# A change to a kernel

A Trainium2 kernel in raw Bass. Each change is traced through the code before it is run; then its result is given, and at the end why.

## The inputs

The reference program's inputs, by name, type and shape:

~~~text
x: float32 [8, 256, 256]
cond_1024: float32 [8, 256]
ctx_1024: float32 [8, 256, 256]
L0_xcond_q_mu: float32 [1, 1, 256]
L0_xcond_q_logsig: float32 [1, 1, 256]
L0_xcond_lnkv_g: float32 [256]
L0_xcond_lnkv_b: float32 [256]
L0_xcond_lnq_g: float32 [256]
L0_xcond_lnq_b: float32 [256]
L0_xcond_lnm_g: float32 [256]
L0_xcond_lnm_b: float32 [256]
L0_xcond_lnp_g: float32 [256]
L0_xcond_lnp_b: float32 [256]
L0_xcond_wk: float32 [256, 256]
L0_xcond_bk: float32 [256]
L0_xcond_wv: float32 [256, 256]
L0_xcond_bv: float32 [256]
L0_xcond_wq: float32 [256, 256]
L0_xcond_bq: float32 [256]
L0_xcond_wu: float32 [256, 256]
L0_xcond_bu: float32 [256]
L0_xcond_w1: float32 [256, 256]
L0_xcond_b1: float32 [256]
L0_xcond_w2: float32 [256, 256]
L0_xcond_b2: float32 [256]
L0_ffn_W_fc: float32 [1024, 256]
L0_ffn_ln_w: float32 [1024]
L0_ffn_ln_b: float32 [1024]
L0_ffn_W_proj: float32 [256, 1024]
~~~

## The kernel

This version passes the check below. Parts that the changes do not touch are left out, as marked.

~~~python
from contextlib import ExitStack
import concourse.bass as bass
from concourse import mybir
F32 = mybir.dt.float32
F16 = mybir.dt.float16
ALU = mybir.AluOpType
ACT = mybir.ActivationFunctionType
AX = mybir.AxisListType
B, N, K, D, H = 8, 256, 256, 256, 1024
ROUNDS = 3
P = 128
C2 = D // P
J2 = N // P
HT = H // P
HALF = 512
LOGIT_SCALE = float(D) ** 0.5
EPS_ATTN = 1e-8
LN_EPS = 1e-5
EPS_TERNARY = 1e-6
STEPS = 2 * B
LEAD = 6
CHUNK = 2 * H * D // P // (ROUNDS - 1) // B
RING = 2
COL = {name: C2 * i for i, name in enumerate(
    ["lnkv_g", "lnkv_b", "lnq_g", "lnm_g", "lnm_b", "bk", "bv", "b1"])}
COL_LNB = C2 * len(COL)
NCOL = COL_LNB + HT
ROW = {name: D * i for i, name in enumerate(["bu", "q_mu", "q_logsig", "lnp_g", "lnp_b", "b2"])}
ROWS_EARLY = 3 * D
ROW_LNW = D * len(ROW)
ROW_COND = ROW_LNW + H
NROW = ROW_COND + B * D
def build(nc, x, ctx_in, w_nat, w_tr, w_fc_t, w_proj_t, cols, rows, out):
    with ExitStack() as stack:
        def sb(name, shape, dt=F32):
            return stack.enter_context(nc.sbuf_tensor(name, [P] + shape, dt))
        def sem(name):
            return stack.enter_context(nc.semaphore(name))
        ps_t = [stack.enter_context(nc.psum_tensor(f"ps_t{i}", [P, HALF], F32)) for i in range(2)]
        ps_mid = [stack.enter_context(nc.psum_tensor(f"ps_mid{i}", [P, HALF], F32)) for i in range(2)]
        ps_low = [stack.enter_context(nc.psum_tensor(f"ps_low{i}", [P, 2, HALF], F32)) for i in range(2)]
        X = sb("X", [B, J2, D])
        S = sb("S", [B, J2, D])
        Y = sb("Y", [B, J2, D])
        XH = sb("XH", [B, J2, D])
        KT = sb("KT", [B, C2, N])
        V = sb("V", [B, J2, D + 2])
        XT = sb("XT", [2, C2, K])
        PR = sb("PR", [4, J2, K])
        GT = sb("GT", [4, C2, K])
        wn = sb("wn", [5, C2, D])
        wt = sb("wt", [3, C2, D])
        Wkq = sb("Wkq", [C2, D])
        Wvu = sb("Wvu", [C2, D])
        wf = sb("wf", [2 * H * D // P])
        w3 = sb("w3", [2 * H * D // P], F16)
        below = sb("below", [CHUNK])
        colv = sb("colv", [NCOL])
        rowv = sb("rowv", [NROW])
        vbias = sb("vbias", [J2, D])
        lnb_out = sb("lnb_out", [J2, D])
        ident = sb("ident", [P])
        ones = sb("ones", [P])
        bcol = sb("bcol", [C2, P])
        lnbh = sb("lnbh", [HT], F16)
        lnbl = sb("lnbl", [HT], F16)
        lnb_row = sb("lnb_row", [D])
        ckv = sb("ckv", [4, 1])
        kgain = sb("kgain", [C2])
        kbias = sb("kbias", [C2])
        b1fold = sb("b1fold", [C2])
        absum = sb("absum", [2])
        thr = sb("thr", [2, 2])
        nmax = sb("nmax", [B, J2])
        rsum = sb("rsum", [B, J2])
        rinv = sb("rinv", [B, J2])
        cinv = sb("cinv", [B, J2, 1])
        mhalf = sb("mhalf", [J2])
        cond_row = rowv[:, ROW_COND:].rearrange("p (b d) -> p b d", b=B)
        def row(name):
            return rowv[:, ROW[name]:ROW[name] + D]
        def col(name, c):
            return colv[:, COL[name] + c:COL[name] + c + 1]
        WK, WV, WU, W1, W2 = range(5)
        TK, TQ, TV = range(3)
# ... lines 86 to 89 left out
        GC = KT[:, :, :, :].rearrange("p b c n -> p (b c n)")[:, 2 * H:4 * H].rearrange("p (r h) -> p r h", r=2)
        XR = PR[:, 0:2]
        vf = V[:, :, :, :].rearrange("p b j d -> p (b j d)")
        def halves(at, n):
            return vf[:, at:at + n // 2].bitcast(F16)
# ... lines 95 to 177 left out
            def __init__(self, name, slots, used, per_item):
                self.slots = slots
                self.used, self.per_item = used, per_item
                self.st = sb(f"{name}_st", [slots, J2, 6])
                self.mv = sb(f"{name}_mv", [slots, J2, 2])
                self.ve = sb(f"{name}_ve", [slots, J2])
                self.nm = sb(f"{name}_nm", [slots, J2])
                self.ab = sb(f"{name}_ab", [slots, 2, J2])
                self.stats_done = sem(f"{name}_stats_done")
                self.moments = sem(f"{name}_moments")
                self.chain = sem(f"{name}_chain")
                self.coef = sem(f"{name}_coef")
# ... lines 190 to 195 left out
        def flat(t, b):
            return t[:, b].rearrange("p j d -> p (j d)")
        def early(n):
            return isinstance(n, int) and n < 2
        def pairs(eng, step, start=0, lo=1, hi=B // 2 - 1):
            for b in range(start, 2 * lo):
                step(b, b % 2, b, None)
            with eng.Fori(lo, hi) as i:
                for u in range(2):
                    step(2 * i + u, u, None, None)
            for b in range(2 * hi, B):
                step(b, b % 2, None, b)
        def in_rounds(eng, step):
            for s in range(LEAD):
                step(0, s, False)
            with eng.Fori(0, ROUNDS - 1) as t:
                for s in range(LEAD, STEPS + LEAD):
                    step(t, s, False)
            for s in range(LEAD, STEPS + LEAD):
                step(ROUNDS - 1, s, True)
        def item(t, s, lag, last):
            i = s - lag
            if i < 0 or (last and i >= STEPS):
                return None
            return t + (i // STEPS), (i // B) % 2, i % B
        def ring(t, half, b):
            return t * STEPS + (B + half * B + b)
        T_FFN = B + ROUNDS * STEPS
        FFN_STEP = STEPS + 1
        def bn_rows(dve, ln, at, tiles):
            dve.sem_inc(dve_held, 1)
            for j in range(J2):
                dve.bn_stats(ln.st[:, at, j], tiles[:, j]).then_inc(ln.stats_done, 1)
        def bn_sum(dve, ln, n, at):
            if ln.slots == 2 and not early(n):
                dve.wait_ge(ln.coef, n - 1)
            dve.wait_ge(ln.stats_done, J2 * n + J2)
            dve.sem_inc(dve_held, 1)
            for j in range(J2):
                dve.bn_aggr(ln.mv[:, at, j], ln.st[:, at, j]).then_inc(ln.moments, 1)
        def ln_coef(pool, ln, n, at, shift=True):
            if ln.slots == 2 and not early(n):
                pool.wait_ge(ln.used, (n - 1) * ln.per_item)
            pool.wait_ge(ln.moments, J2 * n + J2)
            pool.sem_inc(pool_held, 1)
            pool.tensor_scalar(ln.ve[:, at], ln.mv[:, at, :, 1], LN_EPS, None, ALU.add).then_inc(ln.chain, 1)
            if not shift:
                pool.wait_ge(ln.chain, n + 1)
                pool.tensor_tensor(ln.ab[:, at, 0], ln.ve[:, at], mhalf[:], ALU.pow).then_inc(ln.coef, 1)
                return
            pool.tensor_scalar(ln.nm[:, at], ln.mv[:, at, :, 0], -1.0, None, ALU.mult).then_inc(ln.chain, 1)
            pool.wait_ge(ln.chain, n * 3 + 2)
            pool.tensor_tensor(ln.ab[:, at, 0], ln.ve[:, at], mhalf[:], ALU.pow).then_inc(ln.chain, 1)
            pool.wait_ge(ln.chain, n * 3 + 3)
            pool.tensor_tensor(ln.ab[:, at, 1], ln.nm[:, at], ln.ab[:, at, 0], ALU.mult).then_inc(ln.coef, 1)
        def ln_apply(act, ln, n, at, src, dst, ready):
            act.wait_ge(ln.coef, n + 1)
            for j in range(J2):
                last = act.activation(dst[:, j], src[:, j], ACT.Identity,
                                      bias=ln.ab[:, at, 1, j:j + 1], scale=ln.ab[:, at, 0, j:j + 1])
            last.then_inc(ready, 1)
        def centre_gain(dve, ln, n, at, src, dst, gain, done):
            dve.wait_ge(ln.moments, J2 * n + J2)
            for j in range(J2):
                dve.scalar_tensor_tensor(out=dst[:, j], in0=src[:, j], scalar=ln.mv[:, at, j, 0:1], in1=gain,
                                         op0=ALU.subtract, op1=ALU.mult).then_inc(done, 1)
        def rstd_shift(dve, ln, n, at, src, dst, shift, done, ready):
            dve.wait_ge(ln.coef, n + 1)
            dve.wait_ge(done, J2 * n + J2)
            for j in range(J2):
                dve.scalar_tensor_tensor(out=dst[:, j], in0=src[:, j], scalar=ln.ab[:, at, 0, j:j + 1], in1=shift,
                                         op0=ALU.mult, op1=ALU.add).then_inc(ready, 1)
        def blocks_t(pe, dst, src):
            for c in range(C2):
                for j in range(J2):
                    last = pe.transpose(dst[:, c * K + j * P:c * K + (j + 1) * P],
                                        src[:, j, c * P:(c + 1) * P], ident[:])
            last.then_inc(t_ready, 1)
        def product(pe, dst, lhs_t, rhs, n=D):
            for m in range(2):
                for c in range(2):
                    last = pe.matmul(dst(m), lhs_t[:, c, m * P:(m + 1) * P], rhs[:, c, 0:n],
                                     start=(c == 0), stop=(c == 1))
            return last
        def side(ps):
            return lambda m: ps[:, m * D:(m + 1) * D]
        def copy_xt(act, s, u):
            act.wait_ge(t_ready, s + 1)
            act.wait_ge(mid_ready, s + 1)
            act.activation(XT[:, u].rearrange("p c k -> p (c k)"), ps_t[u][:], ACT.Copy).then_inc(t_copied, 1)
        FOLD_CK, FOLD_CV, FOLD_KQ, FOLD_K, FOLD_V, FOLD_ALL = 1, 2, 4, 8, 12, 15
        TERN_ALL = (ROUNDS - 1) * B
# ... lines 288 to 306 left out
        def _(pool):
            pool.memset(ident[:], 0.0).then_inc(consts, 1)
            pool.memset(ones[:], 1.0).then_inc(consts, 1)
            pool.memset(mhalf[:], -0.5).then_inc(consts, 1)
            pool.memset(V[:, :, :, D:D + 1], 1.0).then_inc(consts, 1)
            pool.wait_ge(consts, 1)
            pool.affine_select(out=ident[:], in_=ident[:], compare_op=ALU.not_equal, fill=1.0, base=0,
                               pattern=[[-1, P]], channel_multiplier=1).then_inc(consts, 1)
            pool.wait_ge(consts, 5)
            def prologue(b, u, first, last):
                if last is None:
                    ln_coef(pool, lnc, b + 2, u)
                if first is None or first >= 1:
                    ln_coef(pool, lni, b - 1, 1 - u)
                if last is None or last < B - 1:
                    ln_coef(pool, lnx, b + 1, 1 - u, shift=False)
            ln_coef(pool, lnc, 0, 0)
            ln_coef(pool, lnc, 1, 1)
            ln_coef(pool, lnx, 0, 0, shift=False)
            pairs(pool, prologue)
            ln_coef(pool, lni, B - 1, 1)
            def rstd_g(r, rt):
                if not early(r):
                    pool.wait_ge(o_done, r - 1)
                pool.wait_ge(sq_done, 2 * r + 2)
                pool.sem_inc(pool_held, 1)
                pool.tensor_scalar(grstd[:, rt, 0:1], qsum[:, rt, 0:1], qsum[:, rt, 1:2], H * LN_EPS,
                                   ALU.add, ALU.add).then_inc(g_chain, 1)
                pool.wait_ge(g_chain, 2 * r + 1)
                pool.tensor_tensor(grstd[:, rt, 1:2], grstd[:, rt, 0:1], mhalf[:, 0:1], ALU.pow).then_inc(g_chain, 1)
                pool.wait_ge(g_chain, 2 * r + 2)
                pool.sem_inc(pool_held, 1)
                pool.tensor_scalar(grstd[:, rt, 2:3], grstd[:, rt, 1:2], float(H) ** 0.5, None, ALU.mult)\
                    .then_inc(grstd_ready, 1)
            def ffn(b, u, rt, last=None):
                if rt == 0:
                    rstd_g(2 * b - 1, 1)
                else:
                    if last is None:
                        ln_coef(pool, lnf, b + 2, u, shift=False)
                    rstd_g(2 * b, 0)
                    pool.wait_ge(xf_ready, 2 * b + 2)
                    pool.sem_inc(pool_held, 1)
                    pool.tensor_tensor(flat(X, b), flat(X, b), lnb_out[:].rearrange("p j d -> p (j d)"),
                                       ALU.add).then_inc(x1_shifted, 1)
            def into_ffn(s):
                if (b := s - LEAD) < B:
                    for j in range(J2):
                        pool.tensor_tensor(X[:, b, j], X[:, b, j], row("lnp_b"), ALU.add).then_inc(x_shifted, 1)
                if s in (STEPS - 2, STEPS):
                    k = (s - STEPS + 2) // 2
                    ln_coef(pool, lnf, k, k, shift=False)
                if s == FFN_STEP + 1:
                    pool.wait_ge(lnb_copied, 3)
                    ffn(0, 0, 1)
            def rounds(t, s, last):
                if s == 0:
                    pool.wait_ge(rows_in, 16)
                    for b in range(B):
                        pool.tensor_tensor(cond_row[:, b], cond_row[:, b], row("b2"), ALU.add).then_inc(c_ready, 1)
                    pool.wait_ge(c_ready, B)
                if last:
                    into_ffn(s)
                if it := item(t, s, -3, last):
                    r, half, b = it
                    if half == 0 and s + 3 >= STEPS:
                        ln_coef(pool, lnq, (r - 1) * B + b, b)
                if it := item(t, s, 3, last):
                    r, half, b = it
                    ln_coef(pool, lnp if half else lnm, r * B + b, b)
                if it := item(t, s, 4, last):
                    r, half, b = it
                    if half == 0:
                        pool.wait_ge(xm_ready, r * B + (b + 1))
                        for j in range(J2):
                            pool.tensor_tensor(S[:, b, j], S[:, b, j], cond_row[:, b], ALU.add)\
                                .then_inc(s_shifted, 1)
                    else:
                        pool.wait_ge(p_scaled, r * (J2 * B) + (J2 * b + J2))
                        if last:
                            pool.wait_ge(x_shifted, J2 * b + J2)
                            for j in range(J2):
                                pool.tensor_tensor(X[:, b, j], X[:, b, j], XH[:, b, j], ALU.add)\
                                    .then_inc(x1_ready, 1)
                        else:
                            for j in range(J2):
                                pool.tensor_tensor(Y[:, b, j], XH[:, b, j], row("lnp_b"), ALU.add)\
                                    .then_inc(y_ready, 1)
            in_rounds(pool, rounds)
            def both(b, u, first, last):
                ffn(b, u, 0, last)
                ffn(b, u, 1, last)
            pairs(pool, both, start=1)
            rstd_g(2 * B - 1, 1)
        @block.scalar
        def _(act):
            def load(dst, src, s):
                act.dma_start(dst, src).then_inc(s, 16)
            load(wn[:, WK].rearrange("p c d -> p (c d)"), w_nat[0], wkq_in)
            load(colv[:], cols, cols_in)
            load(wt[:, TK:TQ + 1].rearrange("p w c d -> p w (c d)"), w_tr[0:2].rearrange("w p n -> p w n"), wkq_in)
            load(wn[:, WV:WU + 1].rearrange("p w c d -> p w (c d)"), w_nat[1:3].rearrange("w p n -> p w n"), wvu_in)
            load(wt[:, TV].rearrange("p c d -> p (c d)"), w_tr[2], wvu_in)
            load(rowv[:, 0:ROWS_EARLY], rows[0:ROWS_EARLY].rearrange("(a n) -> a n", a=1)
                 .broadcast_to([P, ROWS_EARLY]), bu_in)
            act.sem_inc(t_copied, RING)
            act.sem_inc(mid_read, 2 * RING)
            ln_apply(act, lnc, 0, 0, S[:, 0], XR[:, 0], xc_ready)
            act.wait_ge(bu_in, 16)
            act.activation(row("q_logsig"), row("q_logsig"), ACT.Exp).then_inc(sig_ready, 1)
            copy_xt(act, 0, 0)
            ln_apply(act, lnc, 1, 1, S[:, 1], XR[:, 1], xc_ready)
            def prologue(b, u, first, last):
                if last is None or last < B - 1:
                    copy_xt(act, b + 1, 1 - u)
                if last is None:
                    ln_apply(act, lnc, b + 2, u, S[:, b + 2], XR[:, u], xc_ready)
                act.wait_ge(w_fold, FOLD_K)
                act.wait_ge(mid_ready, b + (1 + RING))
                for c in range(C2):
                    act.activation(KT[:, b, c], ps_mid[u][:, c * N:(c + 1) * N], ACT.Identity,
                                   bias=kbias[:, c:c + 1], scale=kgain[:, c:c + 1]).then_inc(mid_read, 1)
                if first is None or first >= 1:
                    ln_apply(act, lni, b - 1, 1 - u, Y[:, b - 1], XH[:, b - 1], xq_ready)
            pairs(act, prologue)
            ln_apply(act, lni, B - 1, 1, Y[:, B - 1], XH[:, B - 1], xq_ready)
            def copy_high(b, u):
                act.wait_ge(t_ready, b + (T_FFN + 1))
                if not early(b):
                    act.wait_ge(f1_ready, 4 * b - 4)
                act.activation(XTh[:, u].rearrange("p c k -> p (c k)"), ps_t[0][:], ACT.Copy).then_inc(xth_ready, 1)
            def gelu_half(r, rt, h):
                act.wait_ge(f1_ready, 2 * r + (h + 1))
                if not early(r):
                    act.wait_ge(gc_done, 2 * r - 2)
                act.activation(Gf[:, rt, h * HALF:(h + 1) * HALF], ps_mid[h][:], ACT.Gelu,
                               accum_out=gsum[:, rt, h:h + 1]).then_inc(gelu_done, 1)
            def square_half(r, rt, h):
                act.wait_ge(gneg_ready, r + 1)
                if not early(r):
                    act.wait_ge(grstd_ready, r - 1)
                act.activation(flat(XH, 2 * rt + h), Gf[:, rt, h * HALF:(h + 1) * HALF], ACT.Square, bias=gneg[:, rt:rt + 1],
                               accum_out=qsum[:, rt, h:h + 1]).then_inc(sq_done, 1)
            def high_half(r, rt, h):
                act.wait_ge(tg_ready, 2 * r + (h + 1))
                if not early(r):
                    act.wait_ge(o_ready, r - 1)
                act.activation(GTh[:, rt, 4 * h:4 * h + 4].rearrange("p t k -> p (t k)"), ps_low[rt][:, h],
                               ACT.Copy).then_inc(gth_ready, 1)
            def ffn(b, u, rt, last=None):
                r = 2 * b + rt
                gelu_half(r, rt, 0)
                gelu_half(r, rt, 1)
                if not (isinstance(r, int) and r == 0):
                    high_half(r - 1, 1 - rt, 0)
                    high_half(r - 1, 1 - rt, 1)
                square_half(r, rt, 0)
                square_half(r, rt, 1)
                if rt == 0 and (last is None or last < B - 1):
                    copy_high(b + 1, 1 - u)
            def into_ffn(s):
                if s == STEPS:
                    copy_high(0, 0)
                if s in (FFN_STEP, FFN_STEP + 1):
                    ffn(0, 0, s - FFN_STEP)
            def rounds(t, s, last):
                if it := item(t, s, 0, last):
                    r, half, b = it
                    copy_xt(act, ring(r, half, b), b % 2)
                if s in (1, 2) and isinstance(t, int) and t == 0 and not last:
                    act.wait_ge(ffn_in, 32)
                    raw = wf[:, (s - 1) * C2 * H:s * C2 * H]
                    act.activation(w3[:, (s - 1) * C2 * H:s * C2 * H], raw, ACT.Abs,
                                   accum_out=absum[:, s - 1:s]).then_inc(mag_ready, 1)
                if it := item(t, s, -2, last):
                    r, half, b = it
                    if half == 0 and s + 2 >= STEPS:
                        ln_apply(act, lnq, (r - 1) * B + b, b, Y[:, b], XH[:, b], xq_ready)
                if it := item(t, s, 4, last):
                    r, half, b = it
                    if half == 0:
                        ln_apply(act, lnm, r * B + b, b, S[:, b], XH[:, b], xm_ready)
                    else:
                        ln_apply(act, lnp, r * B + b, b, S[:, b], XH[:, b], xp_ready)
                if it := item(t, s, 1, last):
                    r, half, b = it
                    n = ring(r, half, b)
                    dst = PR if half == 0 else GT
                    if half == 0:
                        act.wait_ge(max_ready, r * B + (b + 1))
                    else:
                        act.wait_ge(mid_ready, n + (1 + RING))
                    if b >= 4:
                        act.wait_ge(low_ready, n - 4 + 1)
                    for j in range(2):
                        src = ps_mid[b % 2][:, j * K:(j + 1) * K]
                        if half == 0:
                            act.activation(dst[:, b % 4, j], src, ACT.Exp, bias=nmax[:, b, j:j + 1],
                                           accum_out=rsum[:, b, j:j + 1]).then_inc(mid_read, 1)
                        else:
                            act.activation(dst[:, b % 4, j], src, ACT.Gelu, bias=b1fold[:, j:j + 1])\
                               .then_inc(mid_read, 1)
                if last:
                    into_ffn(s)
            in_rounds(act, rounds)
            def both(b, u, first, last):
                ffn(b, u, 0, last)
                ffn(b, u, 1, last)
            pairs(act, both, start=1)
            for h in range(2):
                high_half(2 * B - 1, 1, h)
        @block.vector
        def _(dve):
            dve.sem_inc(low_read, 2 * RING)
            def rows_c(b, u):
                dve.wait_ge(ctx_in_sem[u], 8 * b + (16 - 8 * u))
                bn_rows(dve, lnc, u, S[:, b])
            def rows_x(b, u):
                dve.wait_ge(x_in_sem[u], 8 * b + (16 - 8 * u))
                bn_rows(dve, lnx, u, X[:, b])
            def rows_y(b, u):
                dve.wait_ge(y_ready, J2 * b + J2)
                bn_rows(dve, lni, u, Y[:, b])
            rows_c(0, 0)
            bn_sum(dve, lnc, 0, 0)
            dve.wait_ge(cols_in, 16)
            dve.wait_ge(w_prod, 1)
            dve.tensor_tensor(ckv[:, 0:2, 0], ps_low[0][:, 0, 0:2], colv[:, COL["bk"]:COL["bk"] + 2],
                              ALU.add).then_inc(w_fold, 1)
            rows_c(1, 1)
            rows_x(0, 0)
            bn_sum(dve, lnc, 1, 1)
            bn_sum(dve, lnx, 0, 0)
            dve.wait_ge(w_prod, 3)
            dve.tensor_tensor(ckv[:, 2:4, 0], ps_low[0][:, 1, 0:2], colv[:, COL["bv"]:COL["bv"] + 2],
                              ALU.add).then_inc(w_fold, 1)
            for c in range(C2):
# ... lines 544 to 564 left out
            def prologue(b, u, first, last):
# ... lines 566 to 578 left out
                dve.wait_ge(low_ready, b + 1)
                if isinstance(b, int) and b == 0:
                    dve.wait_ge(w_fold, FOLD_V)
                dve.tensor_tensor(V[:, b, :, 0:D], ps_low[u][:, 0].rearrange("p (j d) -> p j d", j=J2), vbias[:],
# ... lines 583 to 596 left out
            def stats_f(b, u):
                dve.wait_ge(x1_ready, J2 * b + J2)
                bn_rows(dve, lnf, u, X[:, b])
                bn_sum(dve, lnf, b, u)
            def apply_f(b, u):
                dve.wait_ge(lnf.coef, b + 1)
                if not early(b):
                    dve.wait_ge(t_ready, b + (T_FFN - 1))
                for j in range(J2):
                    dve.tensor_scalar(XR[:, u, j], X[:, b, j], lnf.mv[:, u, j, 0:1], lnf.ab[:, u, 0, j:j + 1],
                                      ALU.subtract, ALU.mult).then_inc(xf_ready, 1)
            def low_parts(b, u):
                dve.wait_ge(xth_ready, b + 1)
                if not early(b):
                    dve.wait_ge(f1_ready, 4 * b - 4)
                dve.tensor_tensor(XTl[:, u].rearrange("p c k -> p (c k)"), ps_t[0][:],
                                  XTh[:, u].rearrange("p c k -> p (c k)"), ALU.subtract).then_inc(xtl_ready, 1)
            def centre(r, rt):
                dve.wait_ge(gelu_done, 2 * r + 2)
                if not early(r):
                    dve.wait_ge(sq_done, 2 * r - 2)
                dve.tensor_scalar(gneg[:, rt:rt + 1], gsum[:, rt, 0:1], gsum[:, rt, 1:2], -1.0 / H,
                                  ALU.add, ALU.mult).then_inc(gneg_ready, 1)
                if not early(r):
                    dve.wait_ge(tg_ready, 2 * r - 2)
                dve.wait_ge(gneg_ready, r + 1)
                for h in range(2):
                    dve.scalar_tensor_tensor(out=GC[:, rt, h * HALF:(h + 1) * HALF],
                                             in0=Gf[:, rt, h * HALF:(h + 1) * HALF], scalar=gneg[:, rt:rt + 1],
                                             in1=rowv[:, ROW_LNW + h * HALF:ROW_LNW + (h + 1) * HALF],
                                             op0=ALU.add, op1=ALU.mult).then_inc(gc_done, 1)
            def low_half(r, rt, h):
                dve.wait_ge(gth_ready, 2 * r + (h + 1))
                if not early(r):
                    dve.wait_ge(o_ready, r - 1)
                dve.tensor_tensor(GTl[:, rt, 4 * h:4 * h + 4].rearrange("p t k -> p (t k)"), ps_low[rt][:, h],
                                  GTh[:, rt, 4 * h:4 * h + 4].rearrange("p t k -> p (t k)"), ALU.subtract)\
                   .then_inc(gtl_ready, 1)
            def result(b, r, rt):
                dve.wait_ge(o_ready, r + 1)
                dve.wait_ge(grstd_ready, r + 1)
                dve.wait_ge(x1_shifted, b + 1)
                dve.scalar_tensor_tensor(out=X[:, b, rt], in0=ps_t[1][:, 0:D], scalar=grstd[:, rt, 2:3],
                                         in1=X[:, b, rt], op0=ALU.mult, op1=ALU.add).then_inc(o_done, 1)
            def ffn(b, u, rt, last=None):
                r = 2 * b + rt
                first = isinstance(b, int) and b == 0
                if rt == 0 and last is None:
                    stats_f(b + 2, u)
                centre(r, rt)
                if not first:
                    result(b - 1, r - 2, rt)
                if rt == 1 or not first:
                    low_half(r - 1, 1 - rt, 0)
                    low_half(r - 1, 1 - rt, 1)
                if rt == 0 and (last is None or last < B - 1):
                    low_parts(b + 1, 1 - u)
                if rt == 1 and last is None:
                    apply_f(b + 2, u)
            def into_ffn(s):
                if s == STEPS - 4:
                    dve.wait_ge(lnb_prod, 1)
                    dve.tensor_copy(lnb_row[0:1, :], ps_low[0][0:1, 1, 0:D]).then_inc(lnb_copied, 1)
                if s == STEPS - 2:
                    dve.wait_ge(lnb_prod, 2)
                    for j in range(J2):
                        dve.tensor_copy(lnb_out[:, j], ps_low[0][:, 1, D:2 * D]).then_inc(lnb_copied, 1)
                if s in (STEPS - 3, STEPS - 1):
                    k = (s - STEPS + 3) // 2
                    stats_f(k, k)
                if s in (STEPS - 2, STEPS):
                    k = (s - STEPS + 2) // 2
                    apply_f(k, k)
                if s == STEPS:
                    low_parts(0, 0)
                if s in (FFN_STEP, FFN_STEP + 1):
                    ffn(0, 0, s - FFN_STEP)
            def rounds(t, s, last):
                head = isinstance(t, int) and not last
                at_q = item(t, s, -3, last)
                at_q = at_q if at_q and at_q[1] == 0 and s + 3 >= STEPS else None
                if it := item(t, s, 2, last):
                    r, half, b = it
                    if half == 0:
                        dve.wait_ge(mid_read, ring(r, half, b) * 2 + (2 + 2 * RING))
                        dve.reciprocal(rinv[:, b], rsum[:, b]).then_inc(rinv_ready, 1)
                if it := item(t, s, 2, last):
                    r, half, b = it
                    if half == 0:
                        dve.wait_ge(rinv_ready, r * B + (b + 1))
                        for j in range(J2):
                            dve.tensor_scalar(PR[:, b % 4, j], PR[:, b % 4, j], rinv[:, b, j:j + 1], EPS_ATTN,
                                              ALU.mult, ALU.add).then_inc(attn_ready, 1)
                if it := item(t, s, 4, last):
                    r, half, b = it
                    if half == 1:
                        dve.wait_ge(xp_ready, r * B + (b + 1))
                        for j in range(J2):
                            dve.tensor_tensor(XH[:, b, j], XH[:, b, j], row("lnp_g"), ALU.mult)\
                               .then_inc(p_scaled, 1)
                if at_q:
                    r, half, b = at_q
                    dve.wait_ge(y_ready, r * (J2 * B) + (J2 * b + J2))
                    bn_rows(dve, lnq, b, Y[:, b])
                if it := item(t, s, 1, last):
                    r, half, b = it
                    if half == 0:
                        dve.wait_ge(mid_ready, ring(r, half, b) + (1 + RING))
                        dve.tensor_reduce(nmax[:, b], ps_mid[b % 2][:].rearrange("p (j k) -> p j k", j=J2), AX.X,
                                          ALU.max, negate=True).then_inc(max_ready, 1)
                if at_q:
                    r, half, b = at_q
                    bn_sum(dve, lnq, (r - 1) * B + b, b)
                chunk = None
                if not head and not last and s % 2 == 0:
                    k = (s - LEAD) // 2
                    chunk = (t * B + k) * CHUNK
                    cut = bass.ds(chunk, CHUNK)
                if it := item(t, s, 3, last):
                    r, half, b = it
                    n = ring(r, half, b)
                    ps = ps_low[b % 2]
                    dve.wait_ge(low_ready, n + 1)
                    if half == 0:
                        dve.reciprocal(cinv[:, b], ps[:, :, D:D + 1]).then_inc(cinv_ready, 1)
                        if chunk is not None:
                            ternary_below(t * B + k, cut)
                        dve.wait_ge(cinv_ready, r * B + (b + 1))
                        for j in range(J2):
                            dve.scalar_tensor_tensor(out=S[:, b, j], in0=ps[:, j, 0:D], scalar=cinv[:, b, j],
                                                     in1=Y[:, b, j], op0=ALU.mult, op1=ALU.add).then_inc(low_read, 1)
                        ln = lnm
                    else:
                        dve.wait_ge(s_shifted, r * (J2 * B) + (J2 * b + J2))
                        dve.tensor_tensor(flat(S, b), ps[:, 0], flat(S, b), ALU.add).then_inc(low_read, 2)
                        if chunk is not None:
                            ternary_below(t * B + k, cut)
                        ln = lnp
                    dve.wait_ge(low_read, 2 * n + (2 + 2 * RING))
                    bn_rows(dve, ln, b, S[:, b])
                    if chunk is not None:
                        ternary_above(t * B + k, cut, (t * B + k))
                    bn_sum(dve, ln, r * B + b, b)
                if head and s == LEAD - 1:
                    dve.tensor_scalar(thr[:, 0], ps_low[0][:, 1, D + 2:D + 4], 1.0 / (H * D), EPS_TERNARY,
                                      ALU.mult, ALU.add).then_inc(thr_ready, 1)
                    dve.wait_ge(thr_ready, 1)
                    dve.tensor_scalar(thr[:, 1], thr[:, 0], -0.5, None, ALU.mult).then_inc(thr_ready, 1)
                    dve.wait_ge(thr_ready, 2)
                    dve.tensor_scalar(thr[:, 0], thr[:, 1], -1.0, None, ALU.mult).then_inc(thr_ready, 1)
                    dve.wait_ge(thr_ready, 3)
                if last:
                    into_ffn(s)
            def ternary_below(n, cut):
                dve.tensor_scalar(below[:], wf[:, cut], thr_now(1, n), None, ALU.is_lt).then_inc(below_ready, 1)
            def ternary_above(n, cut, done):
                dve.wait_ge(below_ready, n + 1)
                dve.scalar_tensor_tensor(out=w3[:, cut], in0=wf[:, cut], scalar=thr_now(0, n), in1=below[:],
                                         op0=ALU.is_gt, op1=ALU.subtract).then_inc(tern_ready, 1)
            def thr_now(sign, n):
                return thr[:, sign, bass.ds(n_pass[0], 1)]
            n_pass = [None]
            def rounds_with_pass(t, s, last):
                n_pass[0] = t
                rounds(t, s, last)
            in_rounds(dve, rounds_with_pass)
            def both(b, u, first, last):
                ffn(b, u, 0, last)
                ffn(b, u, 1, last)
            pairs(dve, both, start=1)
            result(B - 1, 2 * B - 2, 0)
            for h in range(2):
                low_half(2 * B - 1, 1, h)
            result(B - 1, 2 * B - 1, 1)
        @block.tensor
        def _(pe):
            pe.sem_inc(mid_ready, RING)
            pe.wait_ge(wkq_in, 32)
            pe.wait_ge(cols_in, 16)
            def column(dst, w, v):
                for m in range(C2):
                    for c in range(C2):
                        last = pe.matmul(dst[:, m:m + 1], w[:, c, m * P:(m + 1) * P], v(c),
                                         start=(c == 0), stop=(c == C2 - 1))
                return last
            column(ps_low[0][:, 0], wn[:, WK], lambda c: col("lnkv_b", c)).then_inc(w_prod, 1)
            last = product(pe, side(ps_mid[0]), wt[:, TK], wt[:, TQ])
            pe.wait_ge(wvu_in, 32)
            column(ps_low[0][:, 1], wn[:, WV], lambda c: col("lnkv_b", c)).then_inc(w_prod, 2)
            pe.wait_ge(w_fold, FOLD_CK)
            column(ps_low[1][:, 0], wt[:, TQ], lambda c: ckv[:, c]).then_inc(w_prod, 1)
            product(pe, side(ps_mid[1]), wt[:, TV], wn[:, WU]).then_inc(w_prod, 1)
            pe.wait_ge(cv_spread, 2)
            for c in range(C2):
                last = pe.matmul(ps_low[1][:, 1, 0:D], bcol[:, c], wn[:, WU, c], start=(c == 0), stop=(c == C2 - 1))
            last.then_inc(w_prod, 1)
            pe.wait_ge(consts, 5)
            def context_t(b, u):
                pe.wait_ge(xc_ready, b + 1)
                pe.wait_ge(t_copied, b + 1)
                blocks_t(pe, ps_t[u], XR[:, u])
            def keys_values(b, u):
                pe.wait_ge(t_copied, b + (1 + RING))
                if isinstance(b, int) and b == 0:
                    pe.wait_ge(w_fold, FOLD_V)
                pe.wait_ge(low_read, 2 * b + 2)
                product(pe, side(ps_low[u][:, 0]), XT[:, u], Wvu).then_inc(low_ready, 1)
                pe.wait_ge(mid_read, 2 * b + 2)
                product(pe, side(ps_mid[u]), Wkq, XT[:, u]).then_inc(mid_ready, 1)
            context_t(0, 0)
            def prologue(b, u, first, last):
                if last is None or last < B - 1:
                    context_t(b + 1, 1 - u)
                keys_values(b, u)
# ... lines 811 to 814 left out
            def rows_t(b, u):
                pe.wait_ge(xf_ready, 2 * b + 2)
                if isinstance(b, int) and b == 0:
                    pe.wait_ge(t_copied, T_FFN + RING)
                else:
                    pe.wait_ge(xtl_ready, b)
                blocks_t(pe, ps_t[0], XR[:, u])
            def fc(b, u, r, rt):
                if rt == 0:
                    pe.wait_ge(xtl_ready, b + 1)
                for h in range(2):
                    if isinstance(r, int) and r == 0:
                        pe.wait_ge(mid_read, 2 * T_FFN + 2 * RING)
                    else:
                        pe.wait_ge(gelu_done, 2 * r + (h - 1))
                    parts = [(c, part) for c in range(C2) for part in (XTh, XTl)]
# ... lines 831 to 834 left out
            def hidden_t(r, rt):
                for h in range(2):
                    pe.wait_ge(gc_done, 2 * r + (h + 1))
                    if not early(r):
                        pe.wait_ge(gtl_ready, 2 * r + (h - 3))
                    elif h == 0:
# ... lines 841 to 847 left out
            def proj(r, rt):
                pe.wait_ge(gtl_ready, 2 * r + 2)
                if not (isinstance(r, int) and r == 0):
                    pe.wait_ge(o_done, r)
                for k in range(HT):
                    for part in (GTh, GTl):
                        last = pe.matmul(ps_t[1][:, 0:D], part[:, rt, k], WpT[:, k],
                                         start=(k == 0 and part is GTh), stop=(k == HT - 1 and part is GTl))
                last.then_inc(o_ready, 1)
            def ffn(b, u, rt, last=None):
                r = 2 * b + rt
                first = isinstance(b, int) and b == 0
                fc(b, u, r, rt)
                if rt == 1 or not first:
                    hidden_t(r - 1, 1 - rt)
                if rt == 0 and (last is None or last < B - 1):
                    rows_t(b + 1, 1 - u)
                if not first:
                    proj(r - 2, rt)
            def into_ffn(s):
                if s == STEPS - 4:
                    pe.wait_ge(tern_ready, TERN_ALL)
                    pe.wait_ge(lnb_parts, 2)
                    for k in range(HT):
                        for part in (lnbh, lnbl):
                            last = pe.matmul(ps_low[0][0:1, 1, 0:D], part[:, k:k + 1], WpT[:, k],
                                             start=(k == 0 and part is lnbh), stop=(k == HT - 1 and part is lnbl))
                    last.then_inc(lnb_prod, 1)
                if s == STEPS - 3:
                    pe.wait_ge(lnb_copied, 1)
                    pe.matmul(ps_low[0][:, 1, D:2 * D], ones[0:1, :], lnb_row[0:1, :], start=True, stop=True)\
                      .then_inc(lnb_prod, 1)
                if s == STEPS - 1:
                    rows_t(0, 0)
                if s in (FFN_STEP, FFN_STEP + 1):
                    ffn(0, 0, s - FFN_STEP)
            def rounds(t, s, last):
                if it := item(t, s, 0, last):
                    r, half, b = it
                    if half == 0:
                        pe.wait_ge(xq_ready, r * B + (b + 1))
                    else:
                        pe.wait_ge(xm_ready, r * B + (b + 1))
                    pe.wait_ge(t_copied, ring(r, half, b) + 1)
                    blocks_t(pe, ps_t[b % 2], XH[:, b])
                if it := item(t, s, 1, last):
                    r, half, b = it
                    n = ring(r, half, b)
                    pe.wait_ge(t_copied, n + (1 + RING))
                    pe.wait_ge(mid_read, 2 * n + 2)
                    if half == 0:
                        product(pe, side(ps_mid[b % 2]), KT[:, b], XT[:, b % 2]).then_inc(mid_ready, 1)
                    else:
                        product(pe, side(ps_mid[b % 2]), W1g, XT[:, b % 2]).then_inc(mid_ready, 1)
                if it := item(t, s, 3, last):
                    r, half, b = it
                    n = ring(r, half, b)
                    ps = ps_low[b % 2]
                    if half == 0:
                        pe.wait_ge(attn_ready, r * (J2 * B) + (J2 * b + J2))
                        pe.wait_ge(low_read, 2 * n + 2)
                        if isinstance(t, int) and s == 3 and not last:
                            pe.wait_ge(w_fold, FOLD_ALL)
                        if isinstance(t, int) and s == LEAD - 1 and not last:
                            pe.wait_ge(mag_ready, 2)
                            pe.matmul(ps[:, 1, D + 2:D + 4], ones[:], absum[:], start=True, stop=True)
                        product(pe, lambda m: ps[:, m, 0:D + 1], PR[:, b % 4], V[:, b], D + 1).then_inc(low_ready, 1)
                    else:
                        pe.wait_ge(mid_read, 2 * n + (2 + 2 * RING))
                        pe.wait_ge(low_read, 2 * n + 2)
                        product(pe, side(ps[:, 0]), GT[:, b % 4], wn[:, W2]).then_inc(low_ready, 1)
                if last:
                    into_ffn(s)
            in_rounds(pe, rounds)
            def both(b, u, first, last):
                ffn(b, u, 0, last)
                ffn(b, u, 1, last)
            pairs(pe, both, start=1)
            hidden_t(2 * B - 1, 1)
            proj(2 * B - 2, 0)
            proj(2 * B - 1, 1)
def kernel(**inputs):
    import numpy as np
    import concourse.bacc as bacc
    from concourse.bass_utils import run_bass_kernel_spmd
    g = {k: np.asarray(v) for k, v in inputs.items()}
    xc = {k[len("L0_xcond_"):]: v for k, v in g.items() if k.startswith("L0_xcond_")}
    def tiles(w):
        r, c = w.shape
        return w.reshape(r // P, P, c).transpose(1, 0, 2).reshape(P, -1)
    def columns(v):
        return v.reshape(-1, P).T
    arrays = {
        "x": g["x"],
        "ctx": g["ctx_1024"],
        "w_nat": np.stack([tiles(xc[n]) for n in ("wk", "wv", "wu", "w1", "w2")]),
        "w_tr": np.stack([tiles(xc[n].T) for n in ("wk", "wq", "wv")]),
        "w_fc_t": tiles(g["L0_ffn_W_fc"].T),
        "w_proj_t": tiles(g["L0_ffn_W_proj"].T),
        "cols": np.concatenate([columns(xc[n]) for n in COL] + [columns(g["L0_ffn_ln_b"])], axis=1),
        "rows": np.concatenate([xc[n].reshape(-1) for n in ROW] + [g["L0_ffn_ln_w"], g["cond_1024"].reshape(-1)]),
    }
    arrays = {k: np.ascontiguousarray(v) for k, v in arrays.items()}
    nc = bacc.Bacc("TRN2", target_bir_lowering=False, num_devices=1)
    aps = [nc.dram_tensor(k, v.shape, mybir.dt.from_np(v.dtype), kind="ExternalInput").ap() for k, v in arrays.items()]
    out = nc.dram_tensor("out", g["x"].shape, F32, kind="ExternalOutput").ap()
    build(nc, *aps, out)
    r = run_bass_kernel_spmd(nc, [arrays], core_ids=[0])
    return r.results[0]["out"]
~~~

## The check

Each version is built for the chip and then run in the instruction-level simulator with its race detector on. The run must end, and the outputs must be finite and agree with the reference within bounds. A version can fail by a data race, a semaphore race, a deadlock, NaN or inf, wrong values, a read of memory that it has not written, or a refusal by the build. The simulator fills memory that was never written with NaN and refuses most reads of bytes that still belong to an earlier tile. The race detector takes semaphore waits and drains, with what follows from them, as order. Queue order serves between TensorE's matmuls and transposes, except in the row-tile case below; on another engine it does not order a compute instruction's write after an earlier compute instruction's read, whatever the distance. It also counts as data races, when nothing orders them, two engines on one PSUM bank and 32-partition quadrant, reads included; two matmuls from different row tiles of one tiling mode into one bank and quadrant; and two Pool instructions in which different Q7 cores both read or both write the same 16 partitions, the cores being counted from each operand's start partition. A wait on an engine's compute instruction covers its earlier compute instructions. Most reads of SBUF or PSUM bytes last written under another tensor's name are refused, padding included.

## Change 1, to the kernel above

~~~diff
--- before.py
+++ after.py
@@ -18,7 +18,8 @@
 LN_EPS = 1e-5
 EPS_TERNARY = 1e-6
 STEPS = 2 * B
-LEAD = 6
+LEAD = 7
+SUM_STEP = 5
 CHUNK = 2 * H * D // P // (ROUNDS - 1) // B
 RING = 2
 COL = {name: C2 * i for i, name in enumerate(
@@ -367,9 +368,9 @@
                     pool.wait_ge(c_ready, B)
                 if last:
                     into_ffn(s)
-                if it := item(t, s, -3, last):
-                    r, half, b = it
-                    if half == 0 and s + 3 >= STEPS:
+                if it := item(t, s, -2, last):
+                    r, half, b = it
+                    if half == 0 and s + 2 >= STEPS:
                         ln_coef(pool, lnq, (r - 1) * B + b, b)
                 if it := item(t, s, 3, last):
                     r, half, b = it
@@ -381,7 +382,9 @@
                         for j in range(J2):
                             pool.tensor_tensor(S[:, b, j], S[:, b, j], cond_row[:, b], ALU.add)\
                                 .then_inc(s_shifted, 1)
-                    else:
+                if it := item(t, s, 4 if last else 5, last):
+                    r, half, b = it
+                    if half == 1:
                         pool.wait_ge(p_scaled, r * (J2 * B) + (J2 * b + J2))
                         if last:
                             pool.wait_ge(x_shifted, J2 * b + J2)
@@ -478,9 +481,9 @@
                     raw = wf[:, (s - 1) * C2 * H:s * C2 * H]
                     act.activation(w3[:, (s - 1) * C2 * H:s * C2 * H], raw, ACT.Abs,
                                    accum_out=absum[:, s - 1:s]).then_inc(mag_ready, 1)
-                if it := item(t, s, -2, last):
-                    r, half, b = it
-                    if half == 0 and s + 2 >= STEPS:
+                if it := item(t, s, -1, last):
+                    r, half, b = it
+                    if half == 0 and s + 1 >= STEPS:
                         ln_apply(act, lnq, (r - 1) * B + b, b, Y[:, b], XH[:, b], xq_ready)
                 if it := item(t, s, 4, last):
                     r, half, b = it
@@ -673,8 +676,8 @@
                     ffn(0, 0, s - FFN_STEP)
             def rounds(t, s, last):
                 head = isinstance(t, int) and not last
-                at_q = item(t, s, -3, last)
-                at_q = at_q if at_q and at_q[1] == 0 and s + 3 >= STEPS else None
+                at_q = item(t, s, -2, last)
+                at_q = at_q if at_q and at_q[1] == 0 and s + 2 >= STEPS else None
                 if it := item(t, s, 2, last):
                     r, half, b = it
                     if half == 0:
@@ -687,7 +690,7 @@
                         for j in range(J2):
                             dve.tensor_scalar(PR[:, b % 4, j], PR[:, b % 4, j], rinv[:, b, j:j + 1], EPS_ATTN,
                                               ALU.mult, ALU.add).then_inc(attn_ready, 1)
-                if it := item(t, s, 4, last):
+                if it := item(t, s, 4 if last else 5, last):
                     r, half, b = it
                     if half == 1:
                         dve.wait_ge(xp_ready, r * B + (b + 1))
@@ -737,7 +740,7 @@
                     if chunk is not None:
                         ternary_above(t * B + k, cut, (t * B + k))
                     bn_sum(dve, ln, r * B + b, b)
-                if head and s == LEAD - 1:
+                if head and s == SUM_STEP:
                     dve.tensor_scalar(thr[:, 0], ps_low[0][:, 1, D + 2:D + 4], 1.0 / (H * D), EPS_TERNARY,
                                       ALU.mult, ALU.add).then_inc(thr_ready, 1)
                     dve.wait_ge(thr_ready, 1)
@@ -908,7 +911,7 @@
                         pe.wait_ge(low_read, 2 * n + 2)
                         if isinstance(t, int) and s == 3 and not last:
                             pe.wait_ge(w_fold, FOLD_ALL)
-                        if isinstance(t, int) and s == LEAD - 1 and not last:
+                        if isinstance(t, int) and s == SUM_STEP and not last:
                             pe.wait_ge(mag_ready, 2)
                             pe.matmul(ps[:, 1, D + 2:D + 4], ones[:], absum[:], start=True, stop=True)
                         product(pe, lambda m: ps[:, m, 0:D + 1], PR[:, b % 4], V[:, b], D + 1).then_inc(low_ready, 1)
~~~

### Trace

1. Hunks in order.
   - LEAD goes 6→7, and SUM_STEP=5 is new. LEAD drives the head/loop/tail split, `k = (s - LEAD) // 2` and pool `b := s - LEAD`.
   - Pool lnq coefficients: lag -3→-2 (lnq.ve/nm/ab, chain, coef).
   - Pool half-1 add (Y, or X when last) leaves lag 4 for lag 5, staying at 4 in the last round (XH, Y, y_ready, x1_ready).
   - ACT lnq apply: lag -2→-1 (Y→XH, xq_ready).
   - DVE `at_q`: -3→-2 (lnq.st/mv).
   - DVE lnp_g scale: lag 4→5 outside the last round (XH, p_scaled).
   - DVE thr and PE absum matmul are keyed to SUM_STEP (ps_low[0] bank 1, columns D+2:D+4).

2. Coverage by `in_rounds`. The head has t=0, s=0..6; the loop has two trips (t=0,1), s=7..22; the tail has t=2, s=7..22. For lag L the head ends at i=6-L, each trip covers i=7-L..22-L, and the next starts at i=7-L one round on. The pieces meet.
   - Lag 0: a trip covers 7..22, where 16..22 belong to round t+1, b=0..6; b=7 follows at the next s=7.
   - Lag 5: head i=0,1 (half 0, no action), loop i=2..17. Half 1 (8..15) falls at s=13..20, all eight inside the trip.
   - Tail lag 4: i=3..18, and `last and i >= STEPS` drops 16..18. Half 1 falls at s=12..19. Changing lag loses nothing, because no half-1 item straddles a boundary.

3. lnq counts. With lag -2, `s + 2 >= STEPS` gives i=16..23 at s=14..21, r=t+1, n=t*8+b. ACT lag -1 gives s=15..22, exactly up to the final step. In the tail i≥16 returns None, and in the head s+2 is at most 8. Eight items per trip on DVE, Pool and ACT: xq_ready, lnq.moments and lnq.coef advance as before.

4. Does the later lnq work starve PE? For b in one trip: ACT lnp apply at s=12+b; DVE scale and Pool Y at 13+b; DVE stats/aggregates and Pool coefficients at 14+b; ACT apply at 15+b; PE transpose at 16+b. DVE at 14+b waits `y_ready, r * (J2 * B) + (J2 * b + J2)` from Pool's previous step. Pool at 14+b opens with `ln_coef(pool, lnq, ...)`, waiting on DVE's `bn_sum` of the same step, whose y_ready came from Pool step 13+b. No loop between the two.

5. A crowded middle step, s=19. DVE: scale b=6 (xp_ready from ACT s=18), `bn_rows` b=5 (y_ready from Pool s=18), nmax for i=18 (PE s=19). PE s=19 transposes b=3, needing xq b=3 from ACT s=18; its lag 1 needs ACT's s=18 copy and mid_read for i=16 from ACT s=17. ACT s=19 copies b=3, applies lnq b=4 (Pool s=18), then waits max_ready from DVE's nmax. Every edge points to an earlier step or an earlier place within the step.

6. Pool s=20: coefficients b=6 (DVE s=20), lnm b=1 (DVE s=20), then half-0 add b=0 waiting xm_ready from ACT s=20, then Y b=7 waiting p_scaled. ACT reaches xm b=0 after lnq apply b=5, fed by Pool s=19, and its lnm coefficient is from Pool s=19. DVE s=20 needs Y b=6 from Pool s=19. DVE s=21 takes Y b=7. At s=22 ACT applies b=7, and PE uses it at the following s=7, behind `xq_ready, r * B + (b + 1)`. No deadlock appears.

7. Could ACT overwrite XH[b] at 15+b while Pool still reads it for Y? ACT waits lnq.coef n+1; that Pool instruction comes after DVE moments, which came after y_ready, incremented by the very add that reads XH. Closed by completion semaphores. Pool's read of XH follows p_scaled, and DVE's scale follows xp_ready, so those RAWs also hold.

8. Y[b]: Pool writes at 13+b. Older readers include ACT's previous lnq apply, DVE's `bn_rows` for lnq at 14+b of the round before and DVE's `in1=Y[:, b, j]` at 3+b. The p_scaled wait covers DVE's earlier work, and DVE had waited a later ACT xp_ready. The next DVE read of Y is at 19+b, after its own y_ready wait at 14+b. S[b], rewritten by DVE at 19+b, was read by ACT at 12+b; DVE passed xp_ready at 13+b.

9. Ternary chunks. Even s from 8 to 22 give (s-7)//2 = 0,1,2,...,7. Each has a lag-3 item, i=5..19, so n=0..7 then 8..15, and tern_ready reaches TERN_ALL=16, with below_ready matching `n + 1`. The s=22 chunk is in half 0 of the next round, a branch that issues both pieces too. CHUNK=2048, so cuts end at 2*16384/2... that halving is a slip: CHUNK = 2*1024*256/128/2/8 = 256, and 16 cuts end at 4096, the width of wf.

10. Is `below` rewritten while `ternary_above` still reads it? Chunks are two steps apart. At the odd step between, `low_read` and then stats_done of instructions issued after the earlier `ternary_above` are waited on, and such a wait covers earlier DVE work. Across the trip edge s=22→8, s=7 lies between. Closed.

11. Threshold. PE s=5: i=2, b=2, so ps_low[0], and the absum matmul precedes the product; DVE waits low_ready n+1, so the thr read has its data. The product's start flags clear the bank's bits only, not the bytes at D+2:D+4, as the Trainium skill's PSUM page says. Next PE write there is s=7, i=4, n=12. Its low_read wait 26 is met by item n=10's increments (4 + 22), which precede the thr read, so this wait alone does not order the bank. PE also waits `attn_ready` for b=4, incremented by DVE at s=6, after the thr read and after `thr_ready` waits. Ordered. With LEAD-1 the matmul would have moved to s=6 and ps_low[1]; SUM_STEP keeps both sides on bank set 0. The thr waits finish before the first chunk at s=8.

12. Tail. Pool shifts X[b] at s=7+b (7..14), x1 is made at 12+b after `x_shifted, J2 * b + J2`. `stats_f` at s=13 and 15 needs x1 of b=0 (s=12) and b=1 (s=13), kept by the lag 4. The FFN steps 17 and 18 lie inside 7..22. PE's TERN_ALL wait at s=12 sees 16 increments already issued. The store code and other left-out lines, hidden_t among them, cannot be checked.

13. No operand, shape or allocation is new. The riskiest access is ACT's XH write one step before PE needs it, with Pool's Y read just behind; `act.wait_ge(ln.coef, n + 1)` closes it. The tight bank access is the thr read, closed by `attn_ready`. The forecast is that the version passes.

Verdict before the run: it passes the check (chance of passing: 92 in 100).

### Result

The version passed the check.

## Why change 1 passed

A near version deadlocked:

~~~text
DeadlockException: Deadlock detected!
simulate(): machine quiescent with 9 timeline(s) still parked — deadlock:
  Core 0: PE waits for ACT, ACT waits for PE.
  The program has branches, so an instruction said to be still to come may never run.
  Core 0: PE is stuck at I-4145 (EventSemaphore, just before kernel.py:271): xq_ready (Sem119) is 15 and must be >= 16. ACT I-1535 (Activation, kernel.py:254) adds 1 on each pass of its loop, and ACT is stuck in that loop at I-1423; 6 more instructions would add to it.
[cut]
~~~

From that version to this one:

~~~diff
--- before.py
+++ after.py
@@ -19,5 +19,6 @@
 EPS_TERNARY = 1e-6
 STEPS = 2 * B
-LEAD = 6
+LEAD = 7
+SUM_STEP = 5
 CHUNK = 2 * H * D // P // (ROUNDS - 1) // B
 RING = 2
@@ -740,5 +741,5 @@
                         ternary_above(t * B + k, cut, (t * B + k))
                     bn_sum(dve, ln, r * B + b, b)
-                if head and s == LEAD - 1:
+                if head and s == SUM_STEP:
                     dve.tensor_scalar(thr[:, 0], ps_low[0][:, 1, D + 2:D + 4], 1.0 / (H * D), EPS_TERNARY,
                                       ALU.mult, ALU.add).then_inc(thr_ready, 1)
@@ -911,5 +912,5 @@
                         if isinstance(t, int) and s == 3 and not last:
                             pe.wait_ge(w_fold, FOLD_ALL)
-                        if isinstance(t, int) and s == LEAD - 1 and not last:
+                        if isinstance(t, int) and s == SUM_STEP and not last:
                             pe.wait_ge(mag_ready, 2)
                             pe.matmul(ps[:, 1, D + 2:D + 4], ones[:], absum[:], start=True, stop=True)
~~~

The riskiest place is the lnq apply on ACT, now at lag -1 under `s + 1 >= STEPS`. It must issue eight `xq_ready` increments per loop trip, and the guard opens only at s=15, so b=7 falls at s=22.

The loop runs `range(LEAD, STEPS + LEAD)`. With LEAD=7 that is 7..22, and s=15..22 serves b=0..7. The next trip's s=7 gives i=8 at lag -1, so its guard is closed and nothing is repeated.

The near version has LEAD=6 and runs 6..21. Its s=15..21 serves b=0..6. Item b=7 would fall at s=6 of the next trip, where i=7, but s+1=7 fails the guard, so it is never applied.

The prologue leaves `xq_ready` at 8, and seven more make 15. For r=1, b=7 PE waits `r * B + (b + 1)` = 16 at s=7 of the second trip. The message shows that pair, 15 against 16, with PE and ACT parked on each other.

The deciding rule comes from the code: each guarded item must fall inside one loop window. `LEAD = 7` is what prevents the loss.

On a chip. No chip run of this version is shown, and a pass in the simulator leaves that open.

The trace in hindsight. The forecast was right. Step 3 decided it by counting ACT's applies at "s=15..22, exactly up to the final step", all eight, the last of them at s=22; the near run lacks exactly that one.
Step 9 is false where it says "CHUNK=2048"; 2*1024*256/128/2/8 is 256, as the same step then recounts, and 16 cuts end at 4096.
Step 8 is loose where it puts the next DVE read of Y at 19+b: `bn_rows(dve, lnq, b, Y[:, b])` already reads it at 14+b, right behind the `y_ready` wait, so the order holds all the same.
The pass settles for the simulator the doubts about starvation in steps 4 to 6 and the bank order in step 11. Step 12 left the store code and `hidden_t` open as not printed in full, and rested no finding on them.

To carry over. When a lag moves on an item guarded by a step test such as `s + 1 >= STEPS`, list the steps that serve each b and check that the last one lies inside `range(LEAD, STEPS + LEAD)`, because an item that falls over the loop edge fails the guard on the next trip and its semaphore stays short.
